# A change to a kernel

A Trainium2 kernel in raw Bass. Each change is traced through the code before it is run; then its result is given, and at the end why.

## The kernel

This version passes the check below. Parts that the changes do not touch are left out, as marked.

~~~python
from contextlib import ExitStack
import concourse.bass as bass
from concourse import mybir
F32 = mybir.dt.float32
F32R = mybir.dt.float32r
BF16 = mybir.dt.bfloat16
ALU = mybir.AluOpType
ACT = mybir.ActivationFunctionType
AX = mybir.AxisListType
P = 128
HD = 32
BLOCKS = 4
DMA = 16
ROUND = 12582912.0
QMAX = 127.0
QEPS = 1e-8
LNEPS = 1e-5
MASKED = -1e37
LOWEST = -3e38
def wait_for(eng, sem, count):
    if isinstance(count, int) and count <= 0:
        return
    eng.wait_ge(sem, count)
def stand_alone(eng, passed):
    eng.sem_inc(passed, 1)
def gated_block(nc, x, ctxT, g_xattn, g_ffn, WqT, WkvT, WoT, w1, w2, out):
    B, S, H = x.shape
    L = ctxT.shape[0]
    I = w2.shape[1]
    ST = S // P
    KH = H // P
    NHEAD = H // HD
    GROUPS = NHEAD // BLOCKS
# ... lines 34 to 37 left out
    IT = I // P
    SCALE = float(HD) ** -0.5
# ... lines 40 to 47 left out
    with ExitStack() as top:
        def place(stack):
            return lambda name, shape, dt: stack.enter_context(nc.sbuf_tensor(name, shape, dt))
        def sem(name):
            return top.enter_context(nc.semaphore(name))
        keep = place(top)
        psum = top.enter_context(nc.psum_tensor("psum", [P, 8, 512], F32))
        def bank16(k):
            return psum[:, k, :].bitcast(BF16)
        passed = {n: sem(n + "_passed") for n in ("sp", "pool", "dve")}
# ... lines 58 to 60 left out
        round_bias = keep("round_bias", [P, 1], F32)
# ... lines 62 to 65 left out
        inA = place(stage_a)
        wq_hi = inA("wq_hi", [P, KH, H], F32R)
        wq_lo = inA("wq_lo", [P, KH, H], F32R)
        wo_hi = inA("wo_hi", [P, KH, H], F32R)
        wo_lo = inA("wo_lo", [P, KH, H], F32R)
        wkv_hi = inA("wkv_hi", [P, 2 * H], F32R)
        wkv_lo = inA("wkv_lo", [P, 2 * H], F32R)
        mask = inA("mask", [P, S], F32)
# ... lines 74 to 80 stand in the diff
        xT_hi = inA("xT_hi", [P, KH, S], F32R)
        xT_lo = inA("xT_lo", [P, KH, S], F32R)
        both = inA("both", [P, KH, S], F32)
        craw = inA("craw", [P, S], F32)
        c_hi = inA("c_hi", [P, S], F32R)
# ... lines 86 to 104 left out
        x1 = inA("x1", [P, ST, H], F32)
        xn2 = inA("xn2", [P, ST, H], F32)
        xq = inA("xq", [P, ST, H], BF16)
        xqT = inA("xqT", [P, ST, KH, P], BF16)
        wrow = inA("wrow", [P, I], F32)
        wint = inA("wint", [P, I], BF16)
        wintT = inA("wintT", [P, IT, P], BF16)
        wmax = inA("wmax", [P, 2], F32)
        wstep = inA("wstep", [P, 2], F32)
# ... lines 114 to 125 stand in the diff
        sx2 = inA("sx2", [P, ST], F32)
        ri2 = inA("ri2", [P, ST], F32)
        wq_raw = v[:].rearrange("p a t h -> p (a t) h")
        flat = prob[:].rearrange("p a b k h q -> p (a b k h q)")
        wo_raw = flat[:, 0:KH * H].rearrange("p (k h) -> p k h", k=KH)
        wkv_raw = flat[:, KH * H:(KH + 2) * H]
        spread_f = u[:].rearrange("p g c -> p (g c)")[:, 0:GROUPS * P]
        names = """wq_in wkv_in wo_in g_in const sel table split high gate w_loaded w_max w_step w_inv w_kept w_mag
            w_int w_done w_copied w_stored x_loaded c_loaded xres_loaded q_moved k_moved m_moved x1_stored xq_stored
            ones_set t_done q_done k_done v_done s_done mt_done st_done pv_done bc_done o_done xt_done
# ... lines 136 to 142 stand in the diff
        PIECES = KH + W1T // 2
        w1_rows = w1.rearrange("(m t p) h -> m p t h", t=2, p=P)
        w1_cols = w1_scratch.rearrange("p k (m t c) -> m p t k c", t=2, c=P)
        def is_piece(i):
            return not isinstance(i, int) or 0 <= i < PIECES
        def of_w2(i):
# ... lines 149 to 156 stand in the diff
        BANK = {w[:2]: 6 + i % 2 for i, w in enumerate(WORK)}
        def work_bank(pe, b, what, t):
            i = [w[:2] for w in WORK].index((what, t))
            at, slot = i, b
            while True:
                at -= 2
                if at < 0:
                    at, slot = at + len(WORK), slot - 1
                    if isinstance(slot, int) and slot < -3:
                        break
                w, k, d = WORK[at]
                if is_piece(slot + d) if w == "W" else present(slot + d):
# ... lines 169 to 175 stand in the diff
            with eng.Fori(0, (LOOP[1] - LOOP[0]) // 2) as i:
                for d in range(2):
                    slot(2 * i + LOOP[0] + d, (LOOP[0] + d) % 2, i + (LOOP[0] + d) // 2)
            for b in range(LOOP[1], B + 2):
# ... lines 180 to 182 left out
        x1_bat = x1_scratch.rearrange("(b t) p h -> b p t h", t=ST)
        xq_bat = xq_scratch.rearrange("(b t) p h -> b p t h", t=ST)
        with nc.Block() as block:
            @block.sync
            def _(sp):
                def spread_heads(hi, lo, dst, order, moved, sem_hi, sem_lo, batch, par):
                    for part in sorted(set(order)):
                        src, ready = ((hi, sem_hi), (lo, sem_lo))[part]
                        sp.wait_ge(ready, 2 * batch + 2)
# ... lines 192 to 195 left out
                def load_piece(i):
                    if of_w2(i):
                        sp.dma_start(wrow[:], w2[i * P:(i + 1) * P, :]).then_inc(s["w_loaded"], DMA)
                    else:
                        sp.dma_start(wrow[:, 0:2 * H].rearrange("p (t h) -> p t h", t=2), w1_rows[i - KH]).then_inc(s["w_loaded"], DMA)
# ... lines 201 to 207 left out
                load_piece(0)
                def slot(b, par, turn):
                    nb, tb = b + 1, b - 1
                    if present(nb):
                        wait_for(sp, s["st_done"], PAIRS * (nb - 1))
                        stand_alone(sp, passed["sp"])
                        spread_heads(k_hi, k_lo, ks, (0, 1, 0), s["k_moved"], s["k_hi"], s["k_lo"], nb, 1 - par)
                    if present(b - 2):
# ... lines 216 to 221 stand in the diff
                    if present(nb):
                        spread_heads(q_hi, q_lo, qs, (0, 0, 1), s["q_moved"], s["q_hi"], s["q_lo"], nb, 1 - par)
                    if present(b + 3) and not (isinstance(b, int) and b == -3):
                        sp.wait_ge(s["c_split"], b + 3)
                        stand_alone(sp, passed["sp"])
                        sp.dma_start(craw[:], c_bat[b + 3]).then_inc(s["c_loaded"], DMA)
                    if present(b):
                        wait_for(sp, s["xn2_done"], 2 * b)
                        stand_alone(sp, passed["sp"])
# ... lines 231 to 240 stand in the diff
                        sp.dma_start(xln[:], x_tok[b + 3]).then_inc(s["x_loaded"], DMA)
                    if is_piece(b + 1):
                        for k, (j0, nj) in enumerate(halves(b + 1)):
                            sp.wait_ge(s["w_copied"], 2 * (b + 1) + k + 1)
                            stand_alone(sp, passed["sp"])
                            if of_w2(b + 1):
                                dst = w2_scratch[:, j0:j0 + nj, (b + 1) * P:(b + 2) * P]
                            else:
                                dst = w1_cols[b + 1 - KH][:, k]
                            sp.dma_start(dst, wintT[:, j0:j0 + nj, :]).then_inc(s["w_stored"], DMA)
                run_slots(sp, slot)
                sp.wait_ge(s["w_stored"], 2 * DMA * PIECES)
# ... lines 253 to 255 left out
            def _(pool):
                pool.memset(ident[:], 0.0).then_inc(s["const"], 1)
                pool.memset(mask[:], 0.0).then_inc(s["const"], 1)
                pool.memset(neg_half[:], -0.5).then_inc(s["const"], 1)
# ... lines 260 to 266 left out
                def tables():
                    pool.affine_select(out=mask[:, P:S], in_=mask[:, P:S], compare_op=ALU.is_ge, fill=MASKED, base=0,
                                       pattern=[[-1, P]], channel_multiplier=1).then_inc(s["sel"], 1)
                    for g in range(GROUPS):
                        for o in range(0, HD, GROUPS):
                            last = pool.memset(one_in_4[:, g, o + g:o + g + 1], 1.0)
                    last.then_inc(s["sel"], 1)
                    pool.affine_select(out=lo_tab[:].rearrange("p (g j) -> p g j", j=BLOCKS),
                                       in_=lo_tab[:].rearrange("p (g j) -> p g j", j=BLOCKS),
                                       compare_op=ALU.not_equal, fill=-1.0, base=-GROUPS,
                                       pattern=[[-1, GROUPS], [-HD, BLOCKS]], channel_multiplier=1).then_inc(s["sel"], 1)
                    sv = spread_f.rearrange("p (g j m) -> p g j m", g=GROUPS, m=HD)
                    for n, lo in enumerate((0, GROUPS)):
                        pool.affine_select(out=sv, in_=sv, compare_op=ALU.not_equal, fill=1.0, base=-lo,
# ... lines 281 to 295 stand in the diff
                        if present(b):
                            pool.wait_ge(s["exp_done"], PAIRS * b + pair + 1)
                            stand_alone(pool, passed["pool"])
                            blk = prob[:, (pair // 2) % 2, pair % 2, 0:2, :, :].rearrange("p k h q -> p (k h) q")
                            pool.affine_select(out=blk, in_=blk, compare_op=ALU.is_ge, fill=0.0, base=0,
                                               pattern=[[0, 4], [1, P]], channel_multiplier=-1).then_inc(s["sel_done"], 1)
                    def low_t(t):
                        if present(b + 2):
                            pool.wait_ge(s["t_copied"], 2 * (b + 2) + t + 1)
                            wait_for(pool, s["q_done"], 2 * (b + 2))
                            o = slice(t * P, (t + 1) * P)
                            pool.tensor_tensor(xT_lo[:, :, o], both[:, :, o], xT_hi[:, :, o].bitcast(F32),
                                               ALU.subtract).then_inc(s["t_lo"], 1)
                    def quantise(t):
                        if present(tb):
                            pool.wait_ge(s["ri2"], 2 * tb + t + 1)
                            stand_alone(pool, passed["pool"])
                            pool.tensor_scalar(xn2[:, t, :], xn2[:, t, :], ri2[:, t:t + 1], ROUND,
                                               ALU.mult, ALU.add).then_inc(s["xm_done"], 1)
                            pool.wait_ge(s["xm_done"], 2 * tb + t + 1)
                            wait_for(pool, s["xt_done"], 2 * tb)
                            stand_alone(pool, passed["pool"])
                            pool.tensor_scalar(xq[:, t, :], xn2[:, t, :], 1.0, -ROUND,
                                               ALU.mult, ALU.add).then_inc(s["xq_done"], 1)
# ... lines 320 to 327 left out
                    if present(tb):
                        for k in range(2):
                            pool.wait_ge(s["o_hi"], 2 * tb + k + 1)
# ... lines 331 to 336 stand in the diff
                        stand_alone(pool, passed["pool"])
                        pool.tensor_scalar(c_hi[:], craw[:], 1.0, 0.0, ALU.mult, ALU.add).then_inc(s["c_hi"], 1)
# ... lines 339 to 367 stand in the diff
            @block.scalar
            def _(act):
                def high_weights(name, hi, raw):
                    act.wait_ge(s[name + "_in"], DMA)
                    act.activation(hi[:], raw, ACT.Copy).then_inc(s["high"], 1)
                high_weights("wkv", wkv_hi, wkv_raw)
                high_weights("wq", wq_hi, wq_raw)
                def slot(b, par, turn):
                    nb, tb = b + 1, b - 1
                    if isinstance(b, int) and b == -1:
# ... lines 378 to 380 left out
                    if isinstance(b, int) and b == 0:
                        act.wait_ge(s["split"], 3)
                        act.wait_ge(s["table"], 2)
                    def high_q(m):
                        if present(nb):
                            act.wait_ge(s["q_done"], 2 * nb + m + 1)
                            wait_for(act, s["q_moved"], DMA * MOVES * nb)
                            act.activation(q_hi[:, 2 * m:2 * m + 2, :],
                                           psum[:, BANK["Q", m], :].rearrange("p (g c) -> p g c", c=S), ACT.Copy).then_inc(s["q_hi"], 1)
                    if present(nb):
                        for m in range(2):
                            bank = psum[:, BANK["K", m], :].rearrange("p (g c) -> p g c", c=S)
                            act.wait_ge(s["k_done"], 2 * nb + m + 1)
                            wait_for(act, s["k_moved"], DMA * MOVES * nb)
                            act.activation(k_hi[:, 2 * m:2 * m + 2, :], bank, ACT.Copy).then_inc(s["k_hi"], 1)
# ... lines 396 to 407 stand in the diff
                            wait_for(act, s["o_done"], 2 * tb)
                            act.activation(o_hi[:, 2 * k:2 * k + 2, :], u[:, 2 * k:2 * k + 2, :], ACT.Copy).then_inc(s["o_hi"], 1)
                    high_q(0)
                    if present(b - 2):
                        for t in range(ST):
                            act.wait_ge(s["xt_done"], 2 * (b - 2) + t + 1)
                            wait_for(act, s["xq_stored"], DMA * (b - 2))
                            act.activation(xqT[:, t, :, :].rearrange("p k c -> p (k c)"), bank16(BANK["XT", t])[:, 0:H],
                                           ACT.Copy).then_inc(s["xt_copied"], 1)
                    if present(b):
                        act.wait_ge(s["mt_done"], b + 1)
                        wait_for(act, s["m_moved"], 2 * DMA * b)
                        act.activation(nmT[:], psum[0:2 * NHEAD, 0, 0:S], ACT.Copy).then_inc(s["mt_copied"], 1)
                        act.wait_ge(s["mt_copied"], b + 1)
                        wait_for(act, s["st_done"], PAIRS * (b - 1))
# ... lines 423 to 431 stand in the diff
                        if present(b + 2):
                            act.wait_ge(s["t_done"], 2 * (b + 2) + t + 1)
                            wait_for(act, s["q_done"], 2 * (b + 2))
                            bank = psum[:, BANK["T", t], :].rearrange("p (k c) -> p k c", c=P)
                            act.activation(xT_hi[:, :, t * P:(t + 1) * P], bank, ACT.Copy).then_inc(s["t_hi"], 1)
                            wait_for(act, s["t_lo"], 2 * (b + 2))
                            wait_for(act, s["k_lo"], 2 * (b + 2))
# ... lines 439 to 445 stand in the diff
                    def exps(pair):
                        if present(b):
                            g = pair // 2
                            act.wait_ge(s["st_done"], PAIRS * b + pair + 1)
                            wait_for(act, s["pv_done"], GROUPS * b + g - 1)
                            bank = 2 * (pair % 2)
                            act.activation(prob[:, g % 2, pair % 2].rearrange("p k h q -> p h k q"),
                                           psum[:, bank:bank + 2, 0:CAUSAL].rearrange("p h (k q) -> p h k q", q=P), ACT.Exp,
                                           scale=SCALE).then_inc(s["exp_done"], 1)
                    def copy_u(g):
                        if present(b):
                            act.wait_ge(s["pv_done"], GROUPS * b + g + 1)
                            wait_for(act, s["o_lo"], 2 * b)
                            act.activation(u[:, g, :], psum[:, 4, 0:S], ACT.Copy).then_inc(s["u_copied"], 1)
                    norm1(0)
                    norm1(1)
                    exps(0)
                    exps(1)
                    high_q(1)
# ... lines 465 to 476 stand in the diff
                    high_t(1)
                    exps(5)
                    norm2(1)
# ... lines 480 to 491 stand in the diff
            @block.vector
            def _(dve):
                dve.memset(round_bias[:], ROUND).then_inc(s["table"], 1)
                dve.wait_ge(s["sel"], 1)
                dve.tensor_copy(ident16[:], ident[:]).then_inc(s["table"], 1)
                def low_weights(n, hi, lo, raw):
                    dve.wait_ge(s["high"], n + 1)
                    dve.tensor_tensor(lo[:], raw, hi[:].bitcast(F32), ALU.subtract).then_inc(s["split"], 1)
                dve.memset(ks[3 * HD:3 * HD + 2, :, :, :].bitcast(F32), 1.0).then_inc(s["ones_set"], 1)
                def slot(b, par, turn):
                    nb, tb = b + 1, b - 1
                    if isinstance(b, int) and b == -2:
                        low_weights(0, wkv_hi, wkv_lo, wkv_raw)
                    if isinstance(b, int) and b == -1:
# ... lines 506 to 509 left out
                        dve.tensor_reduce(lo_rows[:], lo_tab[:], AX.X, ALU.add).then_inc(s["table"], 1)
                    def maxima(first, heads):
                        if present(b):
                            for h in range(first, first + heads):
                                for t in range(ST):
                                    n = 2 * h + t
                                    if t == 0:
                                        dve.wait_ge(s["s_done"], NHEAD * b + h + 1)
                                    wait_for(dve, s["max_done"], 2 * NHEAD * b + n - 1)
                                    stand_alone(dve, passed["dve"])
                                    cols = slice(0, P) if t == 0 else slice(P, CAUSAL)
                                    m = mask[:, P:S] if t == 0 else mask[:]
                                    w = P if t == 0 else S
                                    dve.tensor_tensor_reduce(junk[:, n % 2, 0:w], psum[:, h % 4, cols], m, 1.0, LOWEST,
                                                             ALU.add, ALU.max, mx[:, par, t, h:h + 1]).then_inc(s["max_done"], 1)
                    def split_q(m):
                        if present(nb):
                            wait_for(dve, s["q_moved"], DMA * MOVES * nb)
                            dve.wait_ge(s["q_hi"], 2 * nb + m + 1)
                            dve.tensor_tensor(q_lo[:, 2 * m:2 * m + 2, :], psum[:, BANK["Q", m], :].rearrange("p (g c) -> p g c", c=S),
                                              q_hi[:, 2 * m:2 * m + 2, :].bitcast(F32), ALU.subtract).then_inc(s["q_lo"], 1)
                    def normalise(k):
                        if present(tb):
                            dve.wait_ge(s["bc_done"], 2 * tb + k + 1)
                            dve.wait_ge(s["u_copied"], GROUPS * tb + 2 * k + 2)
                            uu = u[:, 2 * k:2 * k + 2, :].rearrange("p g c -> p (g c)")
                            dve.tensor_tensor(uu, psum[:, BANK["BC", k], :], uu, ALU.mult).then_inc(s["on_done"], 1)
                    if present(tb):
                        dve.wait_ge(s["pv_done"], GROUPS * b)
                        wait_for(dve, s["rec_split"], tb)
                        dve.reciprocal(rec[:], psum[:, 5, 0:S]).then_inc(s["rec_done"], 1)
                        dve.wait_ge(s["rec_done"], b)
                        dve.tensor_copy(rec_hi[:], rec[:]).then_inc(s["rec_hi"], 1)
                        dve.wait_ge(s["rec_hi"], b)
# ... lines 544 to 553 stand in the diff
                        dve.wait_ge(s["max_done"], 2 * NHEAD * (b + 1))
                        wait_for(dve, s["mt_done"], b)
                        dve.tensor_scalar(nm[:, :, 0, :], mx[:, par, :, :], -1.0, None, ALU.mult).then_inc(s["nm_hi"], 1)
                        dve.wait_ge(s["nm_hi"], b + 1)
                        dve.scalar_tensor_tensor(out=nm[:, :, 1, :], in0=mx[:, par, :, :], scalar=-1.0,
                                                 in1=nm[:, :, 0, :].bitcast(F32), op0=ALU.mult,
                                                 op1=ALU.subtract).then_inc(s["nm_lo"], 1)
                    if present(b + 2):
                        dve.wait_ge(s["x_loaded"], DMA * (b + 3))
# ... lines 563 to 569 stand in the diff
                        if present(tb):
                            bank = BANK["O", t]
                            dve.wait_ge(s["o_done"], 2 * tb + t + 1)
                            dve.wait_ge(s["xres_loaded"], DMA * (tb + 1))
                            dve.scalar_tensor_tensor(out=x1[:, t, :], in0=psum[:, bank, :], scalar=gates[:, 0:1],
                                                     in1=x1[:, t, :], op0=ALU.mult, op1=ALU.add).then_inc(s["x1_done"], 1)
# ... lines 576 to 582 stand in the diff
                        if present(tb):
                            n = 2 * tb + t + 1
                            dve.wait_ge(s["xn2_done"], n)
                            dve.tensor_reduce(am2[:, t:t + 1], xn2[:, t, :], AX.X, ALU.max,
                                              apply_absolute_value=True).then_inc(s["am2"], 1)
                            dve.wait_ge(s["am2"], n)
                            wait_for(dve, s["xm_done"], 2 * tb)
                            dve.tensor_scalar(sx2[:, t:t + 1], am2[:, t:t + 1], 1.0 / QMAX, QEPS,
                                              ALU.mult, ALU.max).then_inc(s["sx2"], 1)
                            dve.wait_ge(s["sx2"], n)
                            dve.reciprocal(ri2[:, t:t + 1], sx2[:, t:t + 1]).then_inc(s["ri2"], 1)
                            tile = 2 * tb + t
                            at = x_scale[:, tile, :] if isinstance(tile, int) else x_scale[:, bass.ds(tile, 1), :]
                            dve.tensor_copy(at[..., 0:1], sx2[:, t:t + 1]).then_inc(s["sxk"], 1)
                            dve.tensor_scalar(at[..., 1:2], sx2[:, t:t + 1], 1.0 / QMAX, None, ALU.mult).then_inc(s["sxk"], 1)
# ... lines 598 to 600 left out
                    if is_piece(b + 2):
# ... lines 602 to 607 left out
                        dve.tensor_scalar(wstep[:, 0:n], wmax[:, 0:n], 1.0 / QMAX, QEPS, ALU.mult, ALU.max).then_inc(s["w_step"], 1)
                        dve.wait_ge(s["w_step"], i + 1)
                        wait_for(dve, s["w_mag"], i)
                        dve.reciprocal(winv[:, 0:n], wstep[:, 0:n]).then_inc(s["w_inv"], 1)
                        if isinstance(i, int):
                            kept = w_scale[:, W1T + i:W1T + i + 1] if of_w2(i) else w_scale[:, 2 * (i - KH):2 * (i - KH) + 2]
                        else:
                            kept = w_scale[:, bass.ds(2 * (i - KH), 2)]
# ... lines 616 to 621 stand in the diff
                def product(acc, terms, first=True):
                    for n, (lhsT, rhs) in enumerate(terms):
                        last = pe.matmul(acc, lhsT, rhs, start=(n == 0), stop=(n == len(terms) - 1))
                    return last
                pe.wait_ge(s["ones_set"], 1)
                pe.wait_ge(s["sel"], 1)
                def slot(b, par, turn):
                    nb, tb = b + 1, b - 1
                    def transposed(t):
                        if present(b + 2):
                            pe.wait_ge(s["xh_done"], 2 * (b + 2) + t + 1)
                            bank = work_bank(pe, b, "T", t)
                            for k in range(KH):
                                last = pe.transpose(psum[:, bank, k * P:(k + 1) * P],
                                                    xln[:, t, k * P:(k + 1) * P], ident[:])
                            last.then_inc(s["t_done"], 1)
                    def transposed_w(k):
                        if is_piece(b + 1):
                            pe.wait_ge(s["w_int"], b + 2)
                            bank = work_bank(pe, b, "W", k)
                            j0, nj = halves(b + 1)[k]
                            for j in range(nj):
# ... lines 644 to 655 stand in the diff
                                    wait_for(pe, s["exp_done"], PAIRS * b - (1 if h < 2 else 0))
                                K = 3 * HD
                                pe.matmul(psum[:, h % 4, 0:P], qs[0:K, par, h, 0:P], ks[0:K, par, h, 0:P],
                                          start=True, stop=True)
                                pe.matmul(psum[:, h % 4, P:CAUSAL], qs[0:K, par, h, P:S], ks[0:K, par, h, 0:S],
                                          start=True, stop=True).then_inc(s["s_done"], 1)
                    def broadcast(k):
                        if present(tb):
                            pe.wait_ge(s["rec_split"], tb + 1)
                            if isinstance(tb, int) and tb == 0:
                                pe.wait_ge(s["table"], 4)
                            bank = work_bank(pe, b, "BC", k)
                            for g in (2 * k, 2 * k + 1):
                                last = pe.matmul(psum[:, bank, (g % 2) * S:(g % 2 + 1) * S], spread[:, g, :], rec2[:],
                                                 start=True, stop=True)
                            last.then_inc(s["bc_done"], 1)
                    def project(name, m):
                        if present(nb):
                            bank = work_bank(pe, b, name, m)
                            if name == "Q":
                                pe.wait_ge(s["t_lo"], 2 * nb + 2)
                                if isinstance(nb, int) and nb == 0:
                                    pe.wait_ge(s["split"], 2)
                            else:
                                pe.wait_ge(s["c_split"], nb + 1)
                                if isinstance(nb, int) and nb == 0:
                                    pe.wait_ge(s["split"], 1)
                            for g in (2 * m, 2 * m + 1):
# ... lines 684 to 690 left out
                                last = product(acc, terms)
                            last.then_inc(s[name.lower() + "_done"], 1)
                    def values(t):
                        if present(nb):
                            bank = work_bank(pe, b, "V", t)
                            o = slice(t * P, (t + 1) * P)
                            product(psum[:, bank, :], [(cc[:, o], w[:, H:2 * H]) for cc, w in
                                                       ((c_hi, wkv_hi), (c_lo, wkv_hi), (c_hi, wkv_lo))]).then_inc(s["v_done"], 1)
                    def output(t):
                        if present(tb):
                            pe.wait_ge(s["o_lo"], 2 * tb + 2)
                            if isinstance(tb, int) and tb == 0:
                                pe.wait_ge(s["split"], 3)
# ... lines 704 to 707 left out
                    def score_pair(pair):
# ... lines 709 to 713 left out
                        K = 3 * HD + 2
                        for d in range(2):
# ... lines 716 to 719 left out
                            last = pe.matmul(psum[:, bank, P:S], ks[0:K, par, h, P:S], qs[0:K, par, h, P:S],
                                             start=True, stop=True)
                        last.then_inc(s["st_done"], 1)
                    def weigh(g):
                        if not present(b):
                            return
                        pe.wait_ge(s["sel_done"], PAIRS * b + 2 * g + 2)
                        if g == 0:
                            pe.wait_ge(s["v_copied"], 2 * b + 2)
                            wait_for(pe, s["rec_done"], b)
                        wait_for(pe, s["u_copied"], GROUPS * b + g)
                        for bank, k in ((4, 0), (4, 1), (5, 0), (5, 1)):
                            for j in range(BLOCKS):
# ... lines 733 to 737 left out
                                acc = psum[rows, bank, k * P:S]
                                if k == 0:
                                    acc = acc.rearrange("p (k q) -> p k q", q=P)
                                last = pe.matmul(acc, lhsT, rhs, start=start, stop=(k == 1),
                                                 tile_position=(0, HD * j), skip_group_check=True)
                        last.then_inc(s["pv_done"], 1)
                    def transposed_q(t):
                        if present(b - 2):
                            pe.wait_ge(s["xq_done"], 2 * (b - 2) + t + 1)
                            bank = work_bank(pe, b, "XT", t)
# ... lines 748 to 766 stand in the diff
                        for t in range(ST):
                            last = pe.transpose(psum[0:2 * NHEAD, 0, t * P:(t + 1) * P],
# ... lines 769 to 774 stand in the diff
                    score_pair(1)
                    project("Q", 1)
                    score_pair(2)
                    transposed(0)
                    score_pair(3)
                    weigh(0)
                    score_pair(4)
# ... lines 782 to 792 stand in the diff
        inB = place(top)
        w1q = inB("w1q", [P, KH, 2 * I], BF16)
        w2q = inB("w2q", [P, IT, H], BF16)
        diag = inB("diag", [P, 4, P], F32)
        s1 = inB("s1", [P, 2 * I], F32)
        s2 = inB("s2", [P, H], F32)
        xqb = inB("xqb", [P, 4, KH, P], BF16)
        x1b = inB("x1b", [P, 2, H], F32)
        gate = inB("gate", [P, 2, I], F32)
        up = inB("up", [P, 2, I], F32)
# ... lines 803 to 828 left out
        with nc.Block() as block:
# ... lines 830 to 878 left out
            def _(act):
                for n0 in range(0, NW, 4):
# ... lines 881 to 884 left out
                    if k1:
                        last = act.activation(s1[:, n0 * P:(n0 + k1) * P], bank[:, 0:k1 * P], ACT.Copy)
                        last.then_inc(f["steps"], 1)
                    if n0 + k1 < n1:
                        o = (n0 + k1 - W1T) * P
                        act.activation(s2[:, o:o + (n1 - n0 - k1) * P], bank[:, k1 * P:(n1 - n0) * P], ACT.Identity,
                                       scale=gates[:, 1:2]).then_inc(f["steps"], 1)
                def slot(t, r, turn, lap):
# ... lines 893 to 898 left out
                    if is_tile(t - 1):
                        act.wait_ge(f["hinv"], t)
                        act.activation(up[:, (r - 1) % 2, :], up[:, (r - 1) % 2, :], ACT.Identity,
                                       scale=hinv[:, (r - 1) % 2:(r - 1) % 2 + 1], bias=round_bias[:, 0:1]).then_inc(f["hm_done"], 1)
# ... lines 903 to 963 left out
            def _(pe):
# ... lines 965 to 970 left out
                def slot(t, r, turn, lap):
                    def gate_up(c):
                        if is_tile(t):
# ... lines 974 to 976 left out
                            for half in range(2):
# ... lines 978 to 982 left out
                                for k in range(KH):
                                    last = pe.matmul(psum[:, (2 * r + n) % 4, 0:w], xqb[:, r, k, :],
# ... lines 985 to 988 left out
                    if is_tile(t - 2):
                        pe.wait_ge(f["hq_done"], t - 1)
                        for k, (j0, nj) in enumerate(HALVES):
                            wait_for(pe, f["ht_copied"], 2 * (t - 3) + k + 1)
                            for j in range(j0, j0 + nj):
                                last = pe.transpose(bank16(4 + k)[:, (j - j0) * P:(j - j0 + 1) * P],
# ... lines 995 to 998 left out
                    if is_tile(t - 3):
# ... lines 1000 to 1003 left out
                        for j in range(IT):
                            last = pe.matmul(psum[:, 6 + (r - 3) % 2, :], hqT[:, (r - 3) % 2, j, :], w2q[:, j, :],
# ... lines 1006 to 1033 left out
~~~

## The check

Each version is built for the chip and then run in the instruction-level simulator with its race detector on. The run must end, and the outputs must be finite and agree with the reference within bounds. A version can fail by a data race, a semaphore race, a deadlock, NaN or inf, wrong values, a read of memory that it has not written, or a refusal by the build. The simulator fills memory that was never written with NaN and refuses most reads of bytes that still belong to an earlier tile.

## Change 1, to the kernel above

~~~diff
--- before.py
+++ after.py
@@ -74,7 +74,7 @@
         spread = inA("spread", [P, GROUPS, P], F32R)
         one_in_4 = inA("one_in_4", [P, GROUPS, HD], F32)
         lo_rows = inA("lo_rows", [P, 1], F32)
-        neg_half = inA("neg_half", [P, 1], F32)
+        neg_half = inA("neg_half", [P, ST], F32)
         lo_tab = inA("lo_tab", [P, GROUPS * BLOCKS], F32)
         graw = inA("graw", [P, 2], F32)
         xln = inA("xln", [P, ST, H], F32)
@@ -114,12 +114,10 @@
         winv = inA("winv", [P, 2], F32)
         st1 = inA("st1", [P, ST, 6], F32)
         mv1 = inA("mv1", [P, ST, 2], F32)
-        ve1 = inA("ve1", [P, ST], F32)
         rs1 = inA("rs1", [P, ST], F32)
         nb1 = inA("nb1", [P, ST], F32)
         st2 = inA("st2", [P, ST, 6], F32)
         mv2 = inA("mv2", [P, ST, 2], F32)
-        ve2 = inA("ve2", [P, ST], F32)
         rs2 = inA("rs2", [P, ST], F32)
         nb2 = inA("nb2", [P, ST], F32)
         am2 = inA("am2", [P, ST], F32)
@@ -136,7 +134,7 @@
             t_hi o_hi q_hi k_hi mt_copied v_copied exp_done u_copied xn2_done xh_done
             t_lo t_copied k_copied max_done nm_hi nm_lo on_done o_lo q_lo k_lo x1_done xt_copied rec_done rec_hi rec_split
             st1 mv1 st2 mv2 am2 sx2 sxk ri2
-            c_hi c_split sel_done ve1 rs1 nb1 ve2 rs2 nb2 xm_done xq_done""".split()
+            c_hi c_split sel_done rs1 nb1 rs2 nb2 xm_done xq_done""".split()
         s = {n: sem("a_" + n) for n in names}
         def present(batch):
             return not isinstance(batch, int) or 0 <= batch < B
@@ -149,8 +147,8 @@
             return isinstance(i, int) and i < KH
         def halves(i):
             return HALVES if of_w2(i) else [(0, KH), (KH, KH)]
-        WORK = [("K", 0, 1), ("K", 1, 1), ("V", 0, 1), ("V", 1, 1), ("BC", 0, -1), ("BC", 1, -1), ("Q", 0, 1),
-                ("XT", 0, -2), ("XT", 1, -2), ("O", 0, -1), ("O", 1, -1), ("Q", 1, 1), ("T", 0, 2), ("T", 1, 2),
+        WORK = [("K", 0, 1), ("K", 1, 1), ("BC", 0, -1), ("BC", 1, -1), ("Q", 0, 1), ("XT", 0, -2), ("XT", 1, -2),
+                ("O", 0, -1), ("O", 1, -1), ("V", 0, 1), ("V", 1, 1), ("Q", 1, 1), ("T", 0, 2), ("T", 1, 2),
                 ("W", 0, 1), ("W", 1, 1)]
         FREED = {"T": "t_copied", "BC": "on_done", "Q": "q_lo", "K": "k_copied", "O": "x1_done", "V": "v_copied",
                  "XT": "xt_copied", "W": "w_copied"}
@@ -169,7 +167,7 @@
                     wait_for(pe, s[FREED[w]], 2 * (slot + d) + k + 1)
                     break
             return BANK[what, t]
-        LOOP = (3, 11)
+        LOOP = (3, 13)
         def run_slots(eng, slot):
             for b in range(-3, LOOP[0]):
                 slot(b, b % 2, b // 2)
@@ -216,6 +214,10 @@
                         sp.wait_ge(s["xt_copied"], 2 * (b - 2) + 2)
                         stand_alone(sp, passed["sp"])
                         sp.dma_start(xq_bat[b - 2], xqT[:].rearrange("p t k c -> p t (k c)")).then_inc(s["xq_stored"], DMA)
+                    if is_piece(b + 2) and not (isinstance(b, int) and b == -2):
+                        sp.wait_ge(s["w_int"], b + 2)
+                        stand_alone(sp, passed["sp"])
+                        load_piece(b + 2)
                     if present(tb):
                         sp.wait_ge(s["x1_done"], 2 * tb + 2)
                         sp.dma_start(x1_bat[tb], x1[:]).then_inc(s["x1_stored"], DMA)
@@ -231,10 +233,6 @@
                         wait_for(sp, s["x1_stored"], DMA * b)
                         stand_alone(sp, passed["sp"])
                         sp.dma_start(x1[:], x_tok[b]).then_inc(s["xres_loaded"], DMA)
-                    if is_piece(b + 3) and not (isinstance(b, int) and b == -3):
-                        sp.wait_ge(s["w_int"], b + 3)
-                        stand_alone(sp, passed["sp"])
-                        load_piece(b + 3)
                     if present(b + 3) and not (isinstance(b, int) and b == -3):
                         sp.wait_ge(s["t_done"], 2 * (b + 3))
                         stand_alone(sp, passed["sp"])
@@ -281,15 +279,15 @@
                                            pattern=[[-1, GROUPS], [-HD, BLOCKS], [0, HD]],
                                            channel_multiplier=1).then_inc(s["sel"], 1)
                         pool.wait_ge(s["sel"], 5 + n)
-                def rsqrt(mv, ve, rs, nb, n, t, count):
-                    pool.wait_ge(s["mv" + n], count)
+                def rsqrt(mv, rs, nb, n, batch):
+                    pool.wait_ge(s["mv" + n], 2 * batch + 2)
                     stand_alone(pool, passed["pool"])
-                    pool.tensor_scalar(ve[:, t:t + 1], mv[:, t, 1:2], 1.0, LNEPS, ALU.mult, ALU.add).then_inc(s["ve" + n], 1)
-                    pool.wait_ge(s["ve" + n], count)
-                    pool.tensor_tensor(rs[:, t:t + 1], ve[:, t:t + 1], neg_half[:], ALU.pow).then_inc(s["rs" + n], 1)
-                    pool.wait_ge(s["rs" + n], count)
+                    pool.scalar_tensor_tensor(out=rs[:], in0=mv[:, :, 1], scalar=LNEPS, in1=neg_half[:], op0=ALU.add,
+                                              op1=ALU.pow).then_inc(s["rs" + n], 1)
+                    pool.wait_ge(s["rs" + n], batch + 1)
                     stand_alone(pool, passed["pool"])
-                    pool.tensor_scalar(nb[:, t:t + 1], mv[:, t, 0:1], rs[:, t:t + 1], -1.0, ALU.mult, ALU.mult).then_inc(s["nb" + n], 1)
+                    pool.scalar_tensor_tensor(out=nb[:], in0=mv[:, :, 0], scalar=-1.0, in1=rs[:], op0=ALU.mult,
+                                              op1=ALU.mult).then_inc(s["nb" + n], 1)
                 def slot(b, par, turn):
                     tb = b - 1
                     def select(pair):
@@ -331,6 +329,12 @@
                             wait_for(pool, s["o_done"], 2 * tb)
                             pool.tensor_tensor(o_lo[:, 2 * k:2 * k + 2, :], u[:, 2 * k:2 * k + 2, :],
                                                o_hi[:, 2 * k:2 * k + 2, :].bitcast(F32), ALU.subtract).then_inc(s["o_lo"], 1)
+                    if is_piece(b + 1):
+                        n = I if of_w2(b + 1) else 2 * H
+                        pool.wait_ge(s["w_mag"], b + 2)
+                        wait_for(pool, s["w_done"], 2 * (b + 1))
+                        stand_alone(pool, passed["pool"])
+                        pool.tensor_scalar(wint[:, 0:n], wrow[:, 0:n], 1.0, -ROUND, ALU.mult, ALU.add).then_inc(s["w_int"], 1)
                     if present(b + 2):
                         pool.wait_ge(s["c_loaded"], DMA * (b + 3))
                         wait_for(pool, s["v_done"], 2 * (b + 2))
@@ -339,29 +343,20 @@
                         pool.wait_ge(s["c_hi"], b + 3)
                         pool.tensor_tensor(c_lo[:], craw[:], c_hi[:].bitcast(F32), ALU.subtract).then_inc(s["c_split"], 1)
                         wait_for(pool, s["xh_done"], 2 * (b + 2))
-                        for t in range(ST):
-                            rsqrt(mv1, ve1, rs1, nb1, "1", t, 2 * (b + 2) + t + 1)
-                    if present(tb):
-                        wait_for(pool, s["xn2_done"], 2 * tb)
-                        rsqrt(mv2, ve2, rs2, nb2, "2", 0, 2 * tb + 1)
+                        rsqrt(mv1, rs1, nb1, "1", b + 2)
                     select(0)
                     select(1)
                     if present(tb):
-                        rsqrt(mv2, ve2, rs2, nb2, "2", 1, 2 * tb + 2)
+                        wait_for(pool, s["xn2_done"], 2 * tb)
+                        rsqrt(mv2, rs2, nb2, "2", tb)
                     select(2)
                     select(3)
                     low_t(0)
                     select(4)
                     select(5)
-                    low_t(1)
                     select(6)
                     select(7)
-                    if is_piece(b + 2):
-                        n = I if of_w2(b + 2) else 2 * H
-                        pool.wait_ge(s["w_mag"], b + 3)
-                        wait_for(pool, s["w_done"], 2 * (b + 2))
-                        stand_alone(pool, passed["pool"])
-                        pool.tensor_scalar(wint[:, 0:n], wrow[:, 0:n], 1.0, -ROUND, ALU.mult, ALU.add).then_inc(s["w_int"], 1)
+                    low_t(1)
                     quantise(0)
                     quantise(1)
                 run_slots(pool, slot)
@@ -396,12 +391,12 @@
                             wait_for(act, s["k_lo"], 2 * nb)
                             act.wait_ge(s["t_lo"], 2 * (nb + 1))
                             act.activation(both[:, 2 * m:2 * m + 2, :], bank, ACT.Copy).then_inc(s["k_copied"], 1)
-                        for t in range(ST):
-                            act.wait_ge(s["v_done"], 2 * nb + t + 1)
-                            wait_for(act, s["pv_done"], GROUPS * (nb - 1))
-                            if isinstance(nb, int) and nb == 0:
-                                act.wait_ge(s["split"], 2)
-                            act.activation(v[:, 1 - par, t, :], psum[:, BANK["V", t], :], ACT.Copy).then_inc(s["v_copied"], 1)
+                    if is_piece(b + 1):
+                        act.wait_ge(s["w_inv"], b + 2)
+                        for t, w in [(0, I)] if of_w2(b + 1) else [(0, H), (1, H)]:
+                            last = act.activation(wrow[:, t * w:(t + 1) * w], wrow[:, t * w:(t + 1) * w], ACT.Identity,
+                                                  scale=winv[:, t:t + 1], bias=round_bias[:, 0:1])
+                        last.then_inc(s["w_mag"], 1)
                     if present(tb):
                         for k in range(2):
                             act.wait_ge(s["on_done"], 2 * tb + k + 1)
@@ -423,9 +418,16 @@
                         for part in range(2):
                             act.dma_start(qs[3 * HD + part:3 * HD + part + 1, par, :, :].bitcast(F32),
                                           nmT[NHEAD * part:NHEAD * (part + 1), :].bitcast(F32)).then_inc(s["m_moved"], DMA)
+                    if present(nb):
+                        for t in range(ST):
+                            act.wait_ge(s["v_done"], 2 * nb + t + 1)
+                            wait_for(act, s["pv_done"], GROUPS * (nb - 1))
+                            if isinstance(nb, int) and nb == 0:
+                                act.wait_ge(s["split"], 2)
+                            act.activation(v[:, 1 - par, t, :], psum[:, BANK["V", t], :], ACT.Copy).then_inc(s["v_copied"], 1)
                     def norm1(t):
                         if present(b + 2):
-                            act.wait_ge(s["nb1"], 2 * (b + 2) + t + 1)
+                            act.wait_ge(s["nb1"], b + 3)
                             act.activation(xln[:, t, :], xln[:, t, :], ACT.Identity, scale=rs1[:, t:t + 1],
                                            bias=nb1[:, t:t + 1]).then_inc(s["xh_done"], 1)
                     def high_t(t):
@@ -439,7 +441,7 @@
                             act.activation(both[:, :, t * P:(t + 1) * P], bank, ACT.Copy).then_inc(s["t_copied"], 1)
                     def norm2(t):
                         if present(tb):
-                            act.wait_ge(s["nb2"], 2 * tb + t + 1)
+                            act.wait_ge(s["nb2"], tb + 1)
                             wait_for(act, s["xq_done"], 2 * tb)
                             act.activation(xn2[:, t, :], x1[:, t, :], ACT.Identity, scale=rs2[:, t:t + 1],
                                            bias=nb2[:, t:t + 1]).then_inc(s["xn2_done"], 1)
@@ -465,12 +467,6 @@
                     exps(2)
                     high_t(0)
                     exps(3)
-                    if is_piece(b + 2):
-                        act.wait_ge(s["w_inv"], b + 3)
-                        for t, w in [(0, I)] if of_w2(b + 2) else [(0, H), (1, H)]:
-                            last = act.activation(wrow[:, t * w:(t + 1) * w], wrow[:, t * w:(t + 1) * w], ACT.Identity,
-                                                  scale=winv[:, t:t + 1], bias=round_bias[:, 0:1])
-                        last.then_inc(s["w_mag"], 1)
                     norm2(0)
                     copy_u(0)
                     exps(4)
@@ -480,12 +476,6 @@
                     copy_u(1)
                     exps(6)
                     exps(7)
-                    if is_piece(b + 1):
-                        for k, (j0, nj) in enumerate(halves(b + 1)):
-                            act.wait_ge(s["w_done"], 2 * (b + 1) + k + 1)
-                            wait_for(act, s["w_stored"], 2 * DMA * (b + 1))
-                            act.activation(wintT[:, j0:j0 + nj, :].rearrange("p j c -> p (j c)"),
-                                           bank16(BANK["W", k])[:, 0:nj * P], ACT.Copy).then_inc(s["w_copied"], 1)
                     copy_u(2)
                     copy_u(3)
                 run_slots(act, slot)
@@ -544,10 +534,10 @@
                         wait_for(dve, s["bc_done"], 2 * tb)
                         dve.scalar_tensor_tensor(out=rec2[:], in0=rec_hi[:].bitcast(F32), scalar=lo_rows[:, 0:1],
                                                  in1=rec[:], op0=ALU.mult, op1=ALU.add).then_inc(s["rec_split"], 1)
-                    maxima(0, 6)
+                    maxima(0, 4)
                     normalise(0)
                     normalise(1)
-                    maxima(6, 4)
+                    maxima(4, 6)
                     split_q(0)
                     maxima(10, 6)
                     if present(b):
@@ -563,7 +553,7 @@
                         for t in range(ST):
                             dve.bn_stats(st1[:, t, :], xln[:, t, :]).then_inc(s["st1"], 1)
                             dve.wait_ge(s["st1"], 2 * (b + 2) + t + 1)
-                            wait_for(dve, s["nb1"], 2 * (b + 2))
+                            wait_for(dve, s["nb1"], b + 2)
                             stand_alone(dve, passed["dve"])
                             dve.bn_aggr(mv1[:, t, :], st1[:, t, :]).then_inc(s["mv1"], 1)
                     def residual(t):
@@ -576,7 +566,7 @@
                             dve.wait_ge(s["x1_done"], 2 * tb + t + 1)
                             dve.bn_stats(st2[:, t, :], x1[:, t, :]).then_inc(s["st2"], 1)
                             dve.wait_ge(s["st2"], 2 * tb + t + 1)
-                            wait_for(dve, s["nb2"], 2 * tb)
+                            wait_for(dve, s["nb2"], tb)
                             stand_alone(dve, passed["dve"])
                             dve.bn_aggr(mv2[:, t, :], st2[:, t, :]).then_inc(s["mv2"], 1)
                     def step(t):
@@ -616,6 +606,12 @@
                         dve.tensor_copy(kept, wstep[:, 0:n]).then_inc(s["w_kept"], 1)
                     step(0)
                     step(1)
+                    if is_piece(b + 1):
+                        for k, (j0, nj) in enumerate(halves(b + 1)):
+                            dve.wait_ge(s["w_done"], 2 * (b + 1) + k + 1)
+                            wait_for(dve, s["w_stored"], 2 * DMA * (b + 1))
+                            dve.tensor_copy(wintT[:, j0:j0 + nj, :].rearrange("p j c -> p (j c)"),
+                                           bank16(BANK["W", k])[:, 0:nj * P]).then_inc(s["w_copied"], 1)
                 run_slots(dve, slot)
             @block.tensor
             def _(pe):
@@ -644,12 +640,12 @@
                                 last = pe.transpose(bank16(bank)[:, j * P:(j + 1) * P], wint[:, (j0 + j) * P:(j0 + j + 1) * P],
                                                     ident16[:])
                             last.then_inc(s["w_done"], 1)
-                    def scores(first):
+                    def scores(first, heads):
                         if present(b):
                             if first == 0:
                                 pe.wait_ge(s["q_moved"], DMA * MOVES * (b + 1))
                                 pe.wait_ge(s["k_moved"], DMA * MOVES * (b + 1))
-                            for h in range(first, first + 4):
+                            for h in range(first, first + heads):
                                 if h >= 4:
                                     pe.wait_ge(s["max_done"], 2 * (NHEAD * b + h - 3))
                                 else:
@@ -748,19 +744,18 @@
                             for k in range(KH):
                                 last = pe.transpose(bank16(bank)[:, k * P:(k + 1) * P], xq[:, t, k * P:(k + 1) * P], ident16[:])
                             last.then_inc(s["xt_done"], 1)
-                    scores(0)
+                    scores(0, 4)
                     project("K", 0)
                     project("K", 1)
-                    values(0)
-                    values(1)
-                    scores(4)
                     broadcast(0)
                     broadcast(1)
+                    scores(4, 4)
                     project("Q", 0)
-                    scores(8)
+                    scores(8, 2)
                     transposed_q(0)
+                    scores(10, 2)
                     transposed_q(1)
-                    scores(12)
+                    scores(12, 4)
                     output(0)
                     if present(b):
                         pe.wait_ge(s["nm_lo"], b + 1)
@@ -769,6 +764,8 @@
                                                 nm[:, t, :, :].rearrange("p a h -> p (a h)").bitcast(F32), ident[:])
                         last.then_inc(s["mt_done"], 1)
                     output(1)
+                    values(0)
+                    values(1)
                     if present(b):
                         pe.wait_ge(s["m_moved"], 2 * DMA * (b + 1))
                     score_pair(0)
@@ -782,11 +779,11 @@
                     transposed(1)
                     score_pair(5)
                     weigh(1)
-                    transposed_w(0)
-                    transposed_w(1)
                     score_pair(6)
                     score_pair(7)
                     weigh(2)
+                    transposed_w(0)
+                    transposed_w(1)
                     weigh(3)
                 run_slots(pe, slot)
         stage_a.close()
~~~

### Trace

1. The hunks in order.
- `neg_half` grows from [P,1] to [P,ST]; `ve1`, `ve2` and their semaphores go.
- `WORK` moves V0 and V1 behind O1, so banks 6 and 7 are dealt out anew.
- `LOOP` becomes (3, 13).
- SP: the piece load goes from b+3 to b+2, and earlier in the slot.
- Pool: `rsqrt` does both tiles with two `scalar_tensor_tensor`; `wint` moves forward and serves piece b+1; rsqrt2 and `low_t(1)` move back.
- ACT: `w_mag` serves piece b+1 early; V copies follow the `m_moved` DMAs; waits on `nb1`, `nb2` are per batch; the `w_copied` copies leave.
- DVE: maxima split 4/6/6; waits on `nb1`, `nb2` are per batch; `w_copied` copies arrive after `step(1)`.
- PE: scores are cut 4,4,2,2,4; values follow `output(1)`; `transposed_w` follows `weigh(2)`.

2. Do `WORK` and PE issue order agree? New indices give K0 6, K1 7, BC0 6, BC1 7, Q0 6, XT0 7, XT1 6, O0 7, O1 6, V0 7, V1 6, Q1 7, T0 6, T1 7, W0 6, W1 7. PE issues K0 K1 BC0 BC1 Q0 XT0 XT1 O0 O1 V0 V1 Q1 T0 T1 W0 W1, the same sequence. Each use waits on the `FREED` semaphore of the use two places earlier. The Trainium skill (PSUM) says two engines in one bank and quadrant raise a collision; here V0 waits `x1_done` of O0, V1 that of O1, Q1 waits `v_copied` of V0, and T0 that of V1.

3. First trip for V, b = -1: V0 steps back past O0, XT0 and BC1 (batches below 0) to K1 and waits `k_copied` >= 2. V1 passes O1 and XT1 and reaches Q0: `q_lo` >= 1. ACT does `high_q(0)` before its V copies, and DVE does `split_q(0)`; both can be met. At b = 16, if B = 16, BC0 passes the absent K, W, T and V uses and stops at O1 of slot 15, `x1_done` >= 30, which batch 14 meets.

4. Does late V make a cycle? V1 needs `residual(1)`. Ahead of it DVE has the maxima, nm and `bn_stats`, with `nb1` >= b+2, met by Pool's slot b-1, and `x_loaded` from SP's slot b-1. `residual` needs `o_done`; O needs `o_lo`, which Pool issues before `wint` and c_hi. Pool's c_hi waits `v_done` 2*(b+2), so it now waits for V of this slot; rsqrt1 and `select(0)` come after it. ACT's V copies precede `norm1`, so ACT needs nothing from Pool past c_hi for V. PE, ACT and Pool each move on once DVE reaches `residual`.

5. `split_q(1)` needs `high_q(1)`, which on ACT stands behind V copies and `norm1`. It must therefore follow `residual(1)` on DVE. The calls of `residual` and `split_q(1)` are in left-out lines 598 to 600, so their order is not shown. Formerly Q1 waited for O0's `x1_done`, which already forced `residual(0)` first; for `residual(1)` the printed lines prove nothing either way.

6. Scores against maxima, b = 5: heads 4 to 7 wait `max_done` up to 2*(80+4) = 168, which `maxima(0, 4)` gives. `normalise` needs BC, issued before `scores(4, 4)`. Heads 8 and 9 need maxima of heads 4 and 5; heads 10 and 11 need 6 and 7; all lie in `maxima(4, 6)`. XT1 waits Q0's `q_lo`, which comes before `maxima(10, 6)`; `split_q(0)` needs only `high_q(0)`. Heads 12 to 15 need 8 to 11; heads 10 and 11 were issued before them. The chain advances.

7. Weight pieces. Slot -2: DVE scales piece 0. Slot -1: ACT waits `w_inv` >= 1, Pool waits `w_mag` >= 1 and `w_done` >= 0, SP waits `w_int` >= 1 and loads piece 1, DVE then computes its maximum. Slot b in general: ACT and Pool treat b+1, SP loads b+2, DVE scales b+2. SP's wait on `w_int` >= b+2 is for piece b+1, whose Pool instruction comes after `o_lo`; none of that needs SP's later entries of the slot. `wrow` is overwritten only after Pool read it; `wint` only after `w_done` 2*(b+1); `winv` after `w_mag` >= i. PE's `w_int` >= b+2 is met early.

8. Does DVE's `w_copied` stall anything? It waits `w_done`, issued after `weigh(2)`, which needs `copy_u(0)` and `copy_u(1)`; ACT no longer blocks there. Before it, `step` needs `xn2_done`, from norm2, from rsqrt2, which Pool reaches after `select(1)`; ACT's exps 0 and 1 come before norm2. `wintT` reuse waits `w_stored` 2*DMA*(b+1). SP waits `w_copied` at the slot's end. The bf16 PSUM read is at element alignment, and the write is to SBUF.

9. `LOOP`. Is anything out of range at symbolic b = 3..12? At b = 3 the smallest piece is 4 = KH if H = 512, the PSUM row, so `of_w2` false is right. At b = 12 piece 14 and batch 15 are touched, so PIECES >= 15 and B >= 16 are needed. The shapes are left out. The old body reached piece 13 and batch 13; dropping b+3 pieces makes room for two more slots with B = 16 and PIECES = 15, yet this is consistency, not proof. Ten trips divide by two.

10. `rsqrt`: for batch 0 it waits `mv1` >= 2, then `rs1` >= 1; `nb1` becomes 1, and `norm1` waits b+3 = 1 at b = -2. Rewrites of rs and nb wait `xh_done` 2*(b+2) or `xn2_done` 2*tb. DVE rewrites `mv1` after `nb1` >= b+2, so both Pool reads have ended. `neg_half[:]` is memset whole. Values: (var + eps)^-0.5, and (-mean)*rs, as before. All operands are SBUF, [P,2]. Pool took `ALU.pow` before in `tensor_tensor`; whether the builder takes `scalar_tensor_tensor` on this engine the Trainium skill does not say.

11. `low_t(1)` after `select(7)`: it waits `t_copied` of high_t(1), issued earlier on ACT. The next slot's K copy into `both` waits `t_lo` 2*(nb+1), so no overwrite. `v` slot 1-par waits `pv_done` GROUPS*(nb-1), met by the slot before; weigh waits `v_copied` 2*b+2.

12. Weighing: no printed line gives a race, an unmet wait or a wrong value. The riskiest change is V's bank reuse after O, closed by the `x1_done` wait in `work_bank`; the residual doubts are the hidden DVE order (a deadlock if adverse), the loop bounds and the Pool instruction. A pass is the forecast.

Verdict before the run: it passes the check (chance of passing: 76 in 100).

### Result

The version was refused by the build.

~~~text
ValueError: I-612: Engine Pool is invalid for TensorScalarPtr instruction. Must be DVE. A scalar_tensor_tensor runs only on the Vector engine (DVE), and the compiler refuses the program. Use nc.vector.scalar_tensor_tensor
  line 362, in _: run_slots(pool, slot)
  line 173, in run_slots: slot(b, b % 2, b // 2)
  line 346, in slot: rsqrt(mv1, rs1, nb1, "1", b + 2)
  line 285, in rsqrt: pool.scalar_tensor_tensor(out=rs[:], in0=mv[:, :, 1], scalar=LNEPS, in1=neg_half[:], op0=ALU.add,
~~~

## Trying a fix

The message says that `scalar_tensor_tensor`, built as TensorScalarPtr, runs only on the Vector engine. The change gave `rsqrt` two such calls on `pool`, one with `LNEPS` and `ALU.pow`, one for `nb`; the build stops at the first, reached through `rsqrt(mv1, rs1, nb1, "1", b + 2)`. Step 10 only left this open. The second call has the same slip. The repair has to keep one pass per batch over both tiles on Pool, using forms already built there: `tensor_scalar` with immediates, and `tensor_tensor`. Each pair becomes two instructions, with `rs` and `nb` as their own intermediates. Each dependent step needs a wait, and `nb1` and `nb2` must still rise once per batch. So `rs1` and `rs2`, whose only printed waits are in `rsqrt`, count three per batch.

~~~diff
--- before.py
+++ after.py
@@ -283,10 +283,12 @@
                     pool.wait_ge(s["mv" + n], 2 * batch + 2)
                     stand_alone(pool, passed["pool"])
-                    pool.scalar_tensor_tensor(out=rs[:], in0=mv[:, :, 1], scalar=LNEPS, in1=neg_half[:], op0=ALU.add,
-                                              op1=ALU.pow).then_inc(s["rs" + n], 1)
-                    pool.wait_ge(s["rs" + n], batch + 1)
+                    pool.tensor_scalar(rs[:], mv[:, :, 1], 1.0, LNEPS, ALU.mult, ALU.add).then_inc(s["rs" + n], 1)
+                    pool.wait_ge(s["rs" + n], 3 * batch + 1)
+                    pool.tensor_tensor(rs[:], rs[:], neg_half[:], ALU.pow).then_inc(s["rs" + n], 1)
+                    pool.wait_ge(s["rs" + n], 3 * batch + 2)
+                    pool.tensor_tensor(nb[:], mv[:, :, 0], rs[:], ALU.mult).then_inc(s["rs" + n], 1)
+                    pool.wait_ge(s["rs" + n], 3 * batch + 3)
                     stand_alone(pool, passed["pool"])
-                    pool.scalar_tensor_tensor(out=nb[:], in0=mv[:, :, 0], scalar=-1.0, in1=rs[:], op0=ALU.mult,
-                                              op1=ALU.mult).then_inc(s["nb" + n], 1)
+                    pool.tensor_scalar(nb[:], nb[:], 1.0, -1.0, ALU.mult, ALU.mult).then_inc(s["nb" + n], 1)
                 def slot(b, par, turn):
                     tb = b - 1
~~~

Only instruction forms that Pool already took remain. The waits at 3*batch+1, +2 and +3 order every in-place step, and the final `nb` increment still follows both reads of `mv`, so the waits on `nb1` and `nb2` by ACT and DVE hold. ACT's older reads of `rs` and `nb` are covered by `xh_done` and `xn2_done`. The remaining risk is a fault that the refusal hid: likely DVE's left-out order of `residual(1)` and `split_q(1)`, or the new loop bounds. Chance of passing: 77 in 100.

The patched version passed the check.

The run confirms that the patch cures the fault for the check, and that the order and bounds feared in the forecast brought no failure there; it was not run on a chip. The left-out order of `residual(1)` and `split_q(1)` is not printed, but the pass implies it: with `split_q(1)` first, DVE would wait for `q_hi` of Q1, which PE issues only after V1, and V1 waits for the `x1_done` of `residual(1)`, a deadlock. So `residual(1)` comes first. Both tiles still go through `rsqrt` together; given up is the fusion, with four Pool instructions per call instead of two. The check asked for no other change.

## Why change 1 failed

The rule is the builder's own: a `scalar_tensor_tensor` is accepted only on the Vector engine, and neither legal operands nor legal ALU ops lift that. Before the change `rsqrt` was safe because it used only `pool.tensor_scalar` and `pool.tensor_tensor`, with `ALU.pow` in the latter. The other printed `scalar_tensor_tensor` calls are all `dve.` calls.

On a chip. The build refuses this version, so no program exists and nothing reaches a chip.

The trace in hindsight. Step 10 fell short, and the pass forecast of step 12 was wrong. Step 10 left open whether Pool takes a `scalar_tensor_tensor`, and step 12 carried that as a residual doubt, yet the chance stayed at 76. The new operands' buffers and values were examined; the legality of a new instruction on Pool was not settled.

The printed code gave a strong hint, though not proof: the older `scalar_tensor_tensor` calls in the printed lines are `dve.` calls, while Pool's old `rsqrt` used separate `tensor_scalar` and `tensor_tensor` instructions for the same arithmetic. That Pool took `ALU.pow` in `tensor_tensor`, which step 10 also notes, says nothing about a different instruction.

The result does not contradict the ordering steps (2 to 8, and 11): the patched version keeps the `WORK`, `LOOP`, piece and `low_t` changes unaltered. The doubts of steps 5 and 9, on `split_q(1)` and the loop bounds, brought no failure in that run, which is as far as the check goes; the left-out lines themselves remain unseen.

To carry over. When a change fuses Pool instructions into another kind, check first that this instruction exists on Pool: by the builder's message `scalar_tensor_tensor` is accepted only on the Vector engine, however legal its operands and ALU ops are.
